# A change to a kernel

A Trainium2 kernel in raw Bass. Each change is traced through the code before it is run; then its result is given, and at the end why.

## The inputs

The reference program's inputs, by name, type and shape:

~~~text
L0_attn_x: float32 [8, 1024, 256]
L0_attn_w_qkv: float32 [768, 256]
L0_attn_w_proj: float32 [256, 256]
L0_attn_b_proj: float32 [256]
L0_ffn_gate_w: float32 [16, 256]
L0_ffn_gate_b: float32 [16]
L0_ffn_We1: float32 [16, 256, 128]
L0_ffn_be1: float32 [16, 128]
L0_ffn_We2: float32 [16, 128, 256]
L0_ffn_be2: float32 [16, 256]
L0_ffn_We3: float32 [16, 256, 128]
L0_ffn_be3: float32 [16, 128]
L0_ffn_ws1: float32 [256, 256]
L0_ffn_bs1: float32 [256]
L0_ffn_ws2: float32 [256, 256]
L0_ffn_bs2: float32 [256]
L0_ffn_ws3: float32 [256, 256]
L0_ffn_bs3: float32 [256]
~~~

## The kernel

This version passes the check below. Parts that the changes do not touch are left out, as marked.

~~~python
from contextlib import ExitStack
import numpy as np
import concourse.bass as bass
from concourse import mybir
FP32, BF16 = mybir.dt.float32, mybir.dt.bfloat16
I32, U32 = mybir.dt.int32, mybir.dt.uint32
ALU, ACT, AX = mybir.AluOpType, mybir.ActivationFunctionType, mybir.AxisListType
P = 128
BATCHES, SEQ, C = 8, 1024, 256
TOKENS = BATCHES * SEQ
NT = SEQ // P
KC = C // P
E, GROUPS, INTER = 16, 4, 128
PER_GROUP = E // GROUPS
SHARED = 2 * INTER
HALF = SEQ // 2
HEADS, HD = 16, 16
# ... lines 18 to 24 stand in the diff
SPARE_TILES = TILES - 2 * TOKENS // P
XG_ROWS = SPARE + SPARE_TILES * P
TQ = P * 2
# ... lines 28 to 34 stand in the diff
    def __init__(self, k, q=0, n=4):
        self.k, self.q, self.n = k, q, n
    def __add__(self, d):
        return At(self.k + d, self.q, self.n)
    def times(self, m, d=0):
        if isinstance(self.q, int):
            return m * (self.n * self.q + self.k) + d
        return self.q * (m * self.n) + (m * self.k + d)
    def slot(self, n):
        return self.k % n
    def turn(self, n, m, d=0):
        if isinstance(self.q, int):
            return m * ((self.n * self.q + self.k) // n) + d
        return self.q * (m * (self.n // n)) + (m * (self.k // n) + d)
def wait(eng, sem, count):
    if not isinstance(count, int) or count > 0:
        eng.wait_ge(sem, count)
def apart(eng, passed):
    eng.sem_inc(passed, 1)
class Chain:
    def __init__(self, eng, sem, base=0, passed=None):
        self.eng, self.sem, self.base, self.n, self.passed = eng, sem, base, 0, passed
    def did(self, ins):
        self.n += 1
        ins.then_inc(self.sem, 1)
    def settle(self):
        self.eng.wait_ge(self.sem, self.base + self.n)
        if self.passed is not None:
            apart(self.eng, self.passed)
    def then(self, ins):
        self.did(ins)
        self.settle()
def allocate(nc, ctx):
    m = Names()
    def sb(name, shape, dt=FP32):
        return ctx.enter_context(nc.sbuf_tensor(name, shape, dt))
# ... lines 71 to 79 stand in the diff
    m.ws3 = sb("ws3", [P, KC, SHARED])
# ... lines 81 to 85 left out
    m.ident = sb("ident", [P, P])
    m.ones3 = sb("ones3", [P, P], BF16)
    m.ones_b = sb("ones_b", [P, P], BF16)
    m.before = sb("before", [P, P], BF16)
    m.rev = sb("rev", [P, E])
    m.earlier = sb("earlier", [P, GROUPS, GROUPS])
    m.region0 = sb("region0", [P, E])
    m.part = sb("part", [P, 1])
    m.tile_no = sb("tile_no", [P, 2])
# ... lines 95 to 97 left out
    m.pad = sb("pad", [P, ROW])
    m.rows = sb("rows", [P, 2 * NT * ROW])
    m.xnT = sb("xnT", [P, KC, SEQ])
    m.work = sb("work", [P, 4 * HALF])
# ... lines 102 to 111 left out
    m.rr = sb("rr", [P, 2, NT])
# ... lines 113 to 116 left out
    m.pr = sb("pr", [P, NT, E])
    m.sc = sb("sc", [P, NT, E])
    m.ms = sb("ms", [P, NT, E])
# ... lines 120 to 127 stand in the diff
    m.mn = sb("mn", [P, NT * GROUPS, 1])
# ... lines 129 to 131 left out
    m.gt = sb("gt", [P, NT, GROUPS, GROUPS])
# ... lines 133 to 139 stand in the diff
    m.carry = sb("carry", [P, E])
# ... lines 141 to 149 left out
    m.tabr = sb("tabr", [P, 2])
# ... lines 151 to 160 stand in the diff
    m.v_sb = sb("v_sb", [P, 2, KC, P + 1])
# ... lines 162 to 168 stand in the diff
    m.yl = m.rows[:, 0:2 * NT * C].rearrange("p (k n) -> p k n", k=2)
    m.yl2 = m.w13[:, 0:2 * NT * C].rearrange("p (k n) -> p k n", k=2)
# ... lines 171 to 184 stand in the diff
    m.passed = sem("waits_passed")
    made, loaded, split, bounced, zeroed = (sem(n) for n in (
        "setup_pool_steps", "bias_loaded", "bias_split", "bias_bounced", "rows_zeroed"))
    chain_s = sem("setup_dve_steps")
# ... lines 189 to 206 stand in the diff
                          d.x.rearrange("b (p j) c -> b p (j c)", p=P)[0]).then_inc(m.x_in, 16)
            for dst, src in m.loads:
                act.dma_start(dst, src).then_inc(m.weights_in, 16)
        @block.vector
# ... lines 211 to 217 stand in the diff
            nc.vector.tensor_copy(parts[:, 1], bias_r).then_inc(split, 1)
            dve.wait_ge(split, 2)
            ch.then(nc.vector.tensor_tensor(bias_f, bias_r, parts[:, 1], ALU.subtract))
            nc.vector.tensor_copy(parts[:, 2], bias_f).then_inc(split, 1)
# ... lines 222 to 224 left out
        def _(pool):
            ch = Chain(pool, made)
            small = dict(allow_small_or_imprecise_dtypes=True)
            ch.did(nc.gpsimd.memset(m.ident[:], 0.0))
            ch.did(nc.gpsimd.memset(m.ones3[:], 0.0))
            ch.did(nc.gpsimd.memset(m.before[:], 0.0))
            ch.did(nc.gpsimd.memset(m.earlier[:], 0.0))
            ch.did(nc.gpsimd.memset(m.head_mask[:], 1.0))
# ... lines 233 to 238 stand in the diff
            ch.did(nc.gpsimd.iota(m.tile_no[:], [[P, 2]], base=0, channel_multiplier=1, **small))
            ch.settle()
            ch.did(nc.gpsimd.affine_select(out=m.ident[:], in_=m.ident[:], compare_op=ALU.not_equal, fill=1.0,
                                           base=0, pattern=[[-1, P]], channel_multiplier=1))
            ch.did(nc.gpsimd.affine_select(out=m.ones3[:], in_=m.ones3[:], compare_op=ALU.is_ge, fill=1.0,
                                           base=-3, pattern=[[0, P]], channel_multiplier=1))
            ch.did(nc.gpsimd.affine_select(out=m.before[:], in_=m.before[:], compare_op=ALU.is_ge, fill=1.0,
                                           base=0, pattern=[[-1, P]], channel_multiplier=1))
            ch.did(nc.gpsimd.affine_select(out=m.earlier[:], in_=m.earlier[:], compare_op=ALU.is_ge, fill=1.0,
                                           base=0, pattern=[[-1, GROUPS], [1, GROUPS]], channel_multiplier=0))
            hm = m.head_mask[:].rearrange("p (h d) -> p h d", d=HD)
            ch.did(nc.gpsimd.affine_select(out=hm, in_=hm, compare_op=ALU.is_ge, fill=0.0, base=0,
# ... lines 251 to 258 stand in the diff
            ch.did(nc.gpsimd.affine_select(out=m.head_of[:], in_=m.head_of[:], compare_op=ALU.is_ge, fill=0.0,
# ... lines 260 to 266 stand in the diff
    s.rstd_ready = sem(f"rstd_ready{layer}")
# ... lines 268 to 281 left out
    s.y_added = sem(f"y_added{layer}")
# ... lines 283 to 290 stand in the diff
    s.meta_steps = sem(f"meta_steps{layer}")
    s.meta_written = sem(f"meta_written{layer}")
    scattered = [sem(f"scattered{layer}_{h}") for h in range(2)]
    padded = sem(f"padded{layer}")
    if layer == 0:
        x_in, weights_in, loads = m.x_in, m.weights_in, m.loads
        later_in, spare_out = sem("later_weights_in"), sem("spare_out")
    xT_ps, logits_ps, rank_ps = m.bank[0:2], m.bank[2], m.bank[3]
    h1_ps, h3_ps = m.bank[4:6], m.bank[6:8]
    y_ps = [logits_ps[:, C:2 * C], rank_ps[:, C:2 * C]]
    logits = logits_ps[:, 0:NT * E].rearrange("p (i e) -> p i e", e=E)
    ranks = rank_ps[:, 0:(NT + 1) * E].rearrange("p (i e) -> p i e", e=E)
    def batches(eng, body):
        body(At(0, n=2))
        body(At(1, n=2))
# ... lines 306 to 309 left out
        body(At(BATCHES - 1, n=2))
    def is_last(b):
# ... lines 312 to 318 stand in the diff
            with sp.Fori(1, BATCHES) as b:
                sp.dma_start(m.xres[:, bass.ds(b, 1), :, :].rearrange("p b j c -> p (b j c)"),
                             xv[bass.ds(b, 1)].rearrange("b p n -> (b p) n")).then_inc(x_in, 16)
                sp.wait_ge(x_in, b * 16 + 16)
                apart(sp, m.passed)
            for dst, src in later:
                sp.dma_start(dst, src).then_inc(later_in, 16)
            for i in range(SPARE_TILES):
                sp.dma_start(d.xg[SPARE + i * P:SPARE + (i + 1) * P, :], m.pad[:]).then_inc(spare_out, 16)
# ... lines 328 to 331 left out
        def _(sp):
# ... lines 333 to 342 left out
        def _(pe):
            def transpose(b, g):
                pe.wait_ge(s.xn_ready, b.times(1, 1))
                for c in range(KC):
                    n = g * KC + c
                    wait(pe, s.xT_copied, b.times(4, n - 1))
                    for j in range(4):
                        last = nc.tensor.transpose(xT_ps[n % 2][:, j * P:(j + 1) * P],
                                                   m.xs[b.slot(2)][:, 4 * g + j, c * P:(c + 1) * P], m.ident[:])
                    last.then_inc(s.xT_ready, 1)
            def gate(b):
                pe.wait_ge(s.xT_copied, b.times(4, 4))
                wait(pe, s.y_added, b.times(NT, -1))
                for i in range(NT):
                    for c in range(KC):
                        last = nc.tensor.matmul(logits_ps[:, i * E:(i + 1) * E], m.xnT[:, c, i * P:(i + 1) * P],
                                                m.gate_w[:, c, :], start=c == 0, stop=c == KC - 1)
                last.then_inc(s.logits_ready, 1)
            def up(b, u):
                g, mi = divmod(u, 2)
                wait(pe, s.gated_ready, b.times(4, u - 1))
                for ws, bank, ready in ((m.ws1, h1_ps[mi], s.h1_ready), (m.ws3, h3_ps[mi], s.h3_ready)):
                    for c in range(KC):
                        last = nc.tensor.matmul(bank[:], ws[:, c, mi * P:(mi + 1) * P],
                                                m.xnT[:, c, g * HALF:(g + 1) * HALF],
                                                start=c == 0, stop=c == KC - 1)
                    last.then_inc(ready, 1)
            def down(b, g, tiles=range(NT // 2)):
                pe.wait_ge(s.gated_ready, b.times(4, 2 * g + 2))
                pe.wait_ge(s.shift_ready, b.times(1, 1))
                for t in tiles:
                    if t == 1:
                        wait(pe, s.rank_read, b.times(1, 1 if g or is_last(b) else 0))
                    wait(pe, s.y_added, b.times(NT, 4 * g + t - 1))
# ... lines 377 to 383 stand in the diff
                wait(pe, s.rank_read, b.times(1))
                wait(pe, s.y_added, b.times(NT, 0 if is_last(b) else 4))
# ... lines 386 to 400 left out
            transpose(At(0, n=2), 0)
# ... lines 402 to 408 stand in the diff
                up(b, 2)
# ... lines 410 to 419 left out
                down(b, 1, range(0, 2))
# ... lines 421 to 433 stand in the diff
                act.wait_ge(s.rstd_ready, b.times(1, 1))
# ... lines 435 to 444 left out
            def silu(b, u):
                mi = u % 2
                act.wait_ge(s.h1_ready, b.times(4, u + 1))
                nc.scalar.activation(m.silu[:, mi, :], h1_ps[mi][:], ACT.Silu,
                                     bias=m.bs1[:, mi:mi + 1]).then_inc(s.silu_ready, 1)
# ... lines 450 to 466 left out
        def _(dve):
# ... lines 468 to 536 left out
            def second(b, ch):
                ch.then(nc.vector.scalar_tensor_tensor(
                    m.ms2[:].rearrange("p i e -> p (i e)"), m.chosen[:, 0].rearrange("p i e -> p (i e)"), -3e38,
                    m.ms[:].rearrange("p i e -> p (i e)"), ALU.mult, ALU.add))
# ... lines 541 to 551 stand in the diff
                ch.then(TT(m.pos[:], ranks[:, 0:NT, :], per_expert(m.carry), ALU.add))
                TT(m.carry[:], m.carry[:], ranks[:, NT, :], ALU.add).then_inc(s.rank_read, 1)
# ... lines 554 to 560 stand in the diff
            def table(ch):
# ... lines 562 to 567 left out
                a, b_, step = m.nt, m.inc_a, 1
                while step < E:
                    ch.did(nc.vector.tensor_copy(b_[:, 0:step], a[:, 0:step]))
                    ch.then(TT(b_[:, step:], a[:, step:], a[:, 0:E - step], ALU.add))
                    a, b_, step = b_, (m.inc_b if b_ is m.inc_a else m.inc_a), 2 * step
# ... lines 573 to 580 left out
                nc.vector.scalar_tensor_tensor(m.tabf[:, 2:4], m.tile_no[:], float(P), m.first[:], ALU.mult,
                                               ALU.add).then_inc(s.table_ready, 1)
            def table_rows(ch):
# ... lines 584 to 591 stand in the diff
                wait(dve, s.meta_written, b.times(1))
# ... lines 593 to 637 left out
            nc.vector.tensor_copy(m.carry[:], m.region0[:])
# ... lines 639 to 646 stand in the diff
                pool.wait_ge(s.stats_ready, b.times(1, 1))
                wait(pool, scattered[b.slot(2)], b.turn(2, 16 * 2 * NT))
# ... lines 649 to 652 left out
                nc.gpsimd.tensor_scalar(m.nmr[:], m.mr[:], -1.0, None, ALU.mult).then_inc(s.rstd_ready, 1)
            def body(b):
# ... lines 655 to 657 left out
                xs = m.xs[b.slot(2)]
                pool.wait_ge(s.xn_ready, b.times(1, 1))
# ... lines 660 to 669 stand in the diff
                for k in range(2):
                    for i in range(NT):
                        nc.gpsimd.indirect_dma_start(
                            out=d.xg, out_offset=bass.IndirectOffsetOnAxis(ap=m.slots[:, b.slot(2), k, i:i + 1], axis=0),
                            in_=xs[:, i, :], in_offset=None).then_inc(scattered[b.slot(2)], 16)
            small = dict(allow_small_or_imprecise_dtypes=True)
# ... lines 676 to 678 left out
            for h in range(2):
                pool.wait_ge(scattered[h], 16 * NT * BATCHES)
def routed_stage(nc, m, d, sem, layer):
# ... lines 682 to 820 stand in the diff
    s = Names()
    s.routed_in = sem("routed_in")
    s.combined = sem("combined")
# ... lines 824 to 843 left out
    xT_ps, kv_ps, ctx_ps, q_ps = (m.bank[2 * n:2 * n + 2] for n in range(4))
    out_ps, oT_ps, proj_ps = kv_ps, ctx_ps, q_ps
    xn = m.xn
    W = P + CH
    def batches(eng, body):
        body(At(0, n=1))
# ... lines 850 to 854 left out
    with nc.Block() as block:
# ... lines 856 to 858 left out
            def load(b):
                wait(sp, s.combined, b.times(1))
                sp.dma_start(m.yl, yv[bass.ds(b.times(1), 1)].rearrange("b p k n -> (b p) k n")
                             ).then_inc(s.routed_in, 16)
            batches(sp, load)
        @block.tensor
        def _(pe):
            def transpose(b):
                pe.wait_ge(s.a_xn_ready, b.times(1, 1))
                for n in range(4):
                    g, c = divmod(n, KC)
                    wait(pe, s.a_xT_copied, b.times(4, n - 1))
                    for j in range(4):
                        last = nc.tensor.transpose(xT_ps[n % 2][:, j * P:(j + 1) * P],
                                                   xn[:, 4 * g + j, c * P:(c + 1) * P], m.ident[:])
                    last.then_inc(s.a_xT_ready, 1)
# ... lines 875 to 904 left out
            def transpose_out(b, i):
                pe.wait_ge(s.out_scaled, b.times(NT, i + 1))
                wait(pe, s.oT_copied, b.times(NT, i - 1))
# ... lines 908 to 911 left out
            def project(b, i):
                pe.wait_ge(s.oT_copied, b.times(NT, i + 1))
                wait(pe, s.proj_added, b.times(NT, i - 1))
# ... lines 915 to 921 stand in the diff
# ... lines 922 to 941 left out
        def _(act):
# ... lines 943 to 955 left out
            def body(b):
# ... lines 957 to 974 left out
                for i in range(NT):
                    act.wait_ge(s.oT_ready, b.times(NT, i + 1))
                    wait(act, s.proj_ready, b.times(NT, i - 1))
                    nc.scalar.copy(m.oT[:, i % 2, :], oT_ps[i % 2][:, 0:C]).then_inc(s.oT_copied, 1)
# ... lines 979 to 983 left out
        def _(dve):
# ... lines 985 to 994 stand in the diff
                    last = nc.vector.bn_stats(
                        m.stat[:, i, :], m.xres[:, bass.ds(b.times(1), 1), i, :].rearrange("p b c -> p (b c)"))
                ch.did(last)
                ch.settle()
                wait(dve, s.a_rstd_ready, b.times(1))
# ... lines 1000 to 1049 left out
def final_stage(nc, m, d, sem):
    routed_in = [sem(f"f_routed_in{h}") for h in range(2)]
    added, stored, steps_s = sem("f_added"), sem("f_stored"), sem("f_steps")
    buf = [m.yl, m.yl2]
    def batches(eng, body):
        body(At(0, n=2))
        body(At(1, n=2))
# ... lines 1057 to 1059 left out
    with nc.Block() as block:
        @block.sync
        def _(sp):
            yv = d.yt.rearrange("(k b p j) c -> b p k (j c)", k=2, b=BATCHES, p=P)
            def load(b):
                wait(sp, added, b.times(1, -1))
                sp.dma_start(buf[b.slot(2)], yv[bass.ds(b.times(1), 1)].rearrange("b p k n -> (b p) k n")
                             ).then_inc(routed_in[b.slot(2)], 16)
            batches(sp, load)
# ... lines 1069 to 1079 stand in the diff
            ov = d.out.rearrange("b (p j) c -> b p (j c)", p=P)
            def store(b):
                act.wait_ge(added, b.times(1, 1))
# ... lines 1083 to 1086 left out
            act.wait_ge(stored, 16 * BATCHES)
def build(nc, drams):
# ... lines 1089 to 1092 left out
    d.w13 = drams["w13"]
    d.w2 = drams["w2"]
# ... lines 1095 to 1101 left out
    d.be13 = drams["be13"]
    d.biases = drams["biases"]
# ... lines 1104 to 1110 stand in the diff
            return ctx.enter_context(nc.semaphore(name))
# ... lines 1112 to 1125 left out
    w13 = np.concatenate([a[f + "We1"], a[f + "We3"]], axis=2)
# ... lines 1127 to 1153 left out
~~~

## The check

Each version is built for the chip and then run in the instruction-level simulator with its race detector on. The run must end, and the outputs must be finite and agree with the reference within bounds. A version can fail by a data race, a semaphore race, a deadlock, NaN or inf, wrong values, a read of memory that it has not written, or a refusal by the build. The simulator fills memory that was never written with NaN and refuses most reads of bytes that still belong to an earlier tile. The race detector takes semaphore waits and drains, with what follows from them, as order. Queue order serves between TensorE's matmuls and transposes, except in the row-tile case below; on another engine it does not order a compute instruction's write after an earlier compute instruction's read, whatever the distance. It also counts as data races, when nothing orders them, two engines on one PSUM bank and 32-partition quadrant, reads included; two matmuls from different row tiles of one tiling mode into one bank and quadrant; and two Pool instructions in which different Q7 cores both read or both write the same 16 partitions, the cores being counted from each operand's start partition. A wait on an engine's compute instruction covers its earlier compute instructions. Most reads of SBUF or PSUM bytes last written under another tensor's name are refused, padding included.

## Change 1, to the kernel above

~~~diff
--- before.py
+++ after.py
@@ -18,7 +18,7 @@
 CH = P // HD
 LN_EPS = 1e-5
 EPS = float(np.finfo(np.float32).eps)
-ROW = C + 5
+ROW = C + 2
 REGION = TOKENS + P
 TILES = 2 * TOKENS // P + E
 SPARE = E * REGION
@@ -28,7 +28,12 @@
 BE2, BS2 = 0, E * C
 BPROJ = BS2 + C
 NBIAS = BPROJ + C
+NROWS = 2 * C + E * C
+RBS2, RBPROJ, RBE13 = 0, C, 2 * C
+QUAD = 32
 SLOTS = 8
+PAIRS = TILES // 2
+PAIR_SLOTS = SLOTS // 2
 class Names:
     pass
 class At:
@@ -71,9 +76,11 @@
     m.xres = sb("xres", [P, BATCHES, NT, C])
     m.w13 = sb("w13", [P, E * KC * 2 * INTER])
     m.w2 = sb("w2", [P, E * C])
-    m.b13 = sb("b13", [P, 2 * INTER])
-    m.tile_b13 = sb("tile_b13", [P, 2, TILES])
-    m.bias_rows = sb("bias_rows", [P, NBIAS], BF16)
+    m.be2 = sb("be2", [P, E * C])
+    m.bias_rows = sb("bias_rows", [P, RBE13], BF16)
+    m.bias13 = sb("bias13", [P, C], BF16)
+    m.expert_row = sb("expert_row", [P, 1])
+    m.is_expert = sb("is_expert", [P, TILES], BF16)
     m.gate_w = sb("gate_w", [P, KC, E])
     m.gate_b = sb("gate_b", [P, E])
     m.ws1 = sb("ws1", [P, KC, SHARED])
@@ -120,8 +127,9 @@
     m.e1 = sb("e1", [P, NT, E])
     m.ms2 = sb("ms2", [P, NT, E])
     m.pos = sb("pos", [P, NT, E])
-    m.chosen = sb("chosen", [P, 2, NT, E])
-    m.prod = sb("prod", [P, 2, NT, E])
+    m.picks = sb("picks", [P, 2 * 2 * NT * E])
+    m.chosen = m.picks[:, 0:2 * NT * E].rearrange("p (k i e) -> p k i e", k=2, i=NT)
+    m.prod = m.picks[:, 2 * NT * E:4 * NT * E].rearrange("p (k i e) -> p k i e", k=2, i=NT)
     m.hi = sb("hi", [P, NT * GROUPS, 2])
     m.lo = sb("lo", [P, NT * GROUPS, 2])
     m.t1 = sb("t1", [P, NT * GROUPS, 1])
@@ -133,7 +141,7 @@
     m.eq = sb("eq", [P, NT, GROUPS, GROUPS])
     m.rk = sb("rk", [P, NT, GROUPS])
     m.cap = sb("cap", [P, NT * GROUPS])
-    m.weight = sb("weight", [P, 2, NT])
+    m.half_w = sb("half_w", [P, BATCHES, 2, NT])
     m.slot_f = sb("slot_f", [P, 2, NT])
     m.slots = sb("slots", [P, 2, 2, NT], U32)
     m.sel = sb("sel", [P, NT + 1, E], BF16)
@@ -151,10 +159,7 @@
     m.first = sb("first", [P, 2])
     m.pad_to = sb("pad_to", [P, E], I32)
     m.expert_of = sb("expert_of", [P, TILES])
-    m.is_expert = sb("is_expert", [P, TILES])
-    m.rf = sb("rf", [P, SLOTS, 2])
-    m.rw0 = sb("rw0", [P, SLOTS])
-    m.rw = sb("rw", [P, SLOTS])
+    m.rf = sb("rf", [P, SLOTS])
     m.rdest = sb("rdest", [P, SLOTS], U32)
     m.xn = sb("xn", [P, NT, C])
     m.k_sb = sb("k_sb", [P, 2, C])
@@ -162,7 +167,7 @@
     m.mix = sb("mix", [P, KC, P + CH])
     m.den = sb("den", [P, 2, KC, CH])
     m.z = sb("z", [P, 2, KC, CH])
-    m.o_sb = sb("o_sb", [P, 2, C])
+    m.o_sb = m.picks[:, :].rearrange("p (k c) -> p k c", k=2)
     m.oT = sb("oT", [P, 2, C])
     m.bank = [ctx.enter_context(nc.psum_tensor(f"bank{i}", [P, 512], FP32)) for i in range(8)]
     m.xs = [m.rows[:, h * NT * ROW:(h + 1) * NT * ROW].rearrange("p (i r) -> p i r", i=NT) for h in range(2)]
@@ -171,14 +176,14 @@
     def part(at, n, width):
         return m.rows[:, at:at + n * width].rearrange("p (n w) -> p n w", n=n)
     m.rin = part(0, SLOTS, ROW)
-    m.rT = part(SLOTS * ROW, 2, C)
-    m.rsilu = part(SLOTS * ROW + 2 * C, 2, P)
-    m.rgT = part(SLOTS * ROW + 2 * C + 2 * P, 2, P)
-    m.rw13 = part(SLOTS * ROW + 2 * C + 4 * P, 2, KC * C)
+    m.rgT = part(SLOTS * ROW, 2, 2 * P)
+    m.rT = m.work[:, 0:4 * C].rearrange("p (k n) -> p k n", k=2)
+    m.rsilu = m.work[:, 4 * C:4 * C + 4 * P].rearrange("p (k n) -> p k n", k=2)
+    m.rg = m.work[:, 4 * C + 4 * P:4 * C + 8 * P].rearrange("p (k n) -> p k n", k=2)
     m.ry = m.xn
     m.table = m.xnT[0:1, 0, 0:2 * TQ].bitcast(I32)
     m.gT = m.work[:, :].rearrange("p (g m n) -> p g m n", g=2, m=2)
-    m.silu = sb("silu", [P, 2, HALF])
+    m.silu = m.xn[:, 0:2 * HALF // C, :].rearrange("p i c -> p (i c)").rearrange("p (m n) -> p m n", m=2)
     m.qT = m.work[:, :].rearrange("p (m n) -> p m n", m=2)
     return m
 def setup_stage(nc, m, d, sem):
@@ -189,18 +194,28 @@
     m.bias_placed, m.x_in, m.weights_in = sem("bias_placed"), sem("x_in"), sem("ffn_weights_in")
     m.loads = [(m.gate_w[:], d.gate_w), (m.gate_b[:], d.gate_b), (m.ws1[:], d.ws1), (m.ws3[:], d.ws3),
                (m.ws2[:], d.ws2), (m.bs1[:], d.bs1), (m.bs3[:], d.bs3)]
-    nb = NBIAS // P
+    nb = NROWS // P
+    split_at = 2 * C // P
     bias_f, bias_r = m.xn[:, 0, 0:nb], m.xn[:, 1, 0:nb]
     parts = m.xn[:, 2, :].bitcast(BF16)[:, 0:3 * nb].rearrange("p (k n) -> p k n", k=3)
     with nc.Block() as block:
         @block.sync
         def _(sp):
-            sp.dma_start(bias_f, d.biases.rearrange("(p f) -> p f", p=P)).then_inc(loaded, 16)
+            sp.dma_start(bias_f[:, 0:split_at],
+                         d.biases[BS2:BS2 + 2 * C].rearrange("(p f) -> p f", p=P)).then_inc(loaded, 16)
+            sp.dma_start(bias_f[:, split_at:nb],
+                         d.be13.rearrange("e n -> (e n)").rearrange("(p f) -> p f", p=P)).then_inc(loaded, 16)
             sp.wait_ge(split, 3)
-            sp.dma_start(d.bias_parts.rearrange("k (p f) -> p k f", p=P), parts).then_inc(bounced, 16)
-            sp.wait_ge(bounced, 16)
-            sp.wait_ge(zeroed, 1)
-            sp.dma_start(m.bias_rows[0:3, :], d.bias_parts).then_inc(m.bias_placed, 16)
+            sp.dma_start(d.bias_parts[:, 0:RBE13].rearrange("k (p f) -> p k f", p=P),
+                         parts[:, :, 0:split_at]).then_inc(bounced, 16)
+            sp.dma_start(d.bias_parts[:, RBE13:NROWS].rearrange("k (p f) -> p k f", p=P),
+                         parts[:, :, split_at:nb]).then_inc(bounced, 16)
+            sp.wait_ge(bounced, 32)
+            sp.wait_ge(zeroed, 2)
+            sp.dma_start(m.bias_rows[0:3, :], d.bias_parts[:, 0:RBE13]).then_inc(m.bias_placed, 16)
+            for k in range(3):
+                sp.dma_start(m.bias13[k * QUAD:k * QUAD + E, :],
+                             d.bias_parts[k, RBE13:NROWS].rearrange("(e n) -> e n", e=E)).then_inc(m.bias_placed, 16)
         @block.scalar
         def _(act):
             act.dma_start(m.xres[:, 0, :, :].rearrange("p j c -> p (j c)"),
@@ -211,7 +226,8 @@
         def _(dve):
             ch = Chain(dve, chain_s)
             nc.vector.memset(m.bias_rows[:, :].bitcast(U32), 0).then_inc(zeroed, 1)
-            dve.wait_ge(loaded, 16)
+            nc.vector.memset(m.bias13[:, :].bitcast(U32), 0).then_inc(zeroed, 1)
+            dve.wait_ge(loaded, 32)
             nc.vector.tensor_copy(parts[:, 0], bias_f).then_inc(split, 1)
             dve.wait_ge(split, 1)
             ch.then(nc.vector.tensor_tensor(bias_r, bias_f, parts[:, 0], ALU.subtract))
@@ -233,6 +249,7 @@
             ch.did(nc.gpsimd.memset(m.minus_half[:], -0.5))
             ch.did(nc.gpsimd.memset(m.head_of[:], 1.0))
             ch.did(nc.gpsimd.memset(m.pad[:], 0.0))
+            ch.did(nc.gpsimd.memset(m.expert_row[:], -1.0))
             ch.did(nc.gpsimd.iota(m.rev[:], [[-1, E]], base=E, channel_multiplier=0, **small))
             ch.did(nc.gpsimd.iota(m.region0[:], [[REGION, E]], base=0, channel_multiplier=0, **small))
             ch.did(nc.gpsimd.iota(m.part[:], [[1, 1]], base=0, channel_multiplier=1, **small))
@@ -251,8 +268,13 @@
                                            pattern=[[-HD, CH], [0, HD]], channel_multiplier=1))
             ch.did(nc.gpsimd.affine_select(out=m.head_of[:], in_=m.head_of[:], compare_op=ALU.is_ge, fill=0.0,
                                            base=0, pattern=[[-HD, CH]], channel_multiplier=1))
+            for k in range(3):
+                ch.settle()
+                ch.did(nc.gpsimd.iota(m.expert_row[k * QUAD:k * QUAD + E, :], [[1, 1]], base=0, channel_multiplier=1,
+                                      **small))
+            ch.settle()
             ch.did(nc.gpsimd.memset(m.pad[:, C:C + 1], float(2 * TOKENS)))
-            ch.did(nc.gpsimd.memset(m.pad[:, C + 1:C + 3], -1.0))
+            ch.did(nc.gpsimd.memset(m.pad[:, C + 1:C + 2], -1.0))
             ch.settle()
             ch.did(nc.gpsimd.affine_select(out=hm, in_=hm, compare_op=ALU.is_ge, fill=0.0, base=HD - 1,
                                            pattern=[[HD, CH], [0, HD]], channel_multiplier=-1))
@@ -260,7 +282,7 @@
                                            base=HD - 1, pattern=[[HD, CH]], channel_multiplier=-1))
             ch.settle()
 ROUTE_STEPS = 36
-META_STEPS = 6
+META_STEPS = 5
 def ffn_route_stage(nc, m, d, sem, layer):
     s = Names()
     s.stats_ready = sem(f"stats_ready{layer}")
@@ -283,8 +305,6 @@
     s.weights_ready = sem(f"weights_ready{layer}")
     s.slots_ready = sem(f"slots_ready{layer}")
     s.pads_ready = sem(f"pads_ready{layer}")
-    s.is_expert_ready = sem(f"is_expert_ready{layer}")
-    s.tile_b13_ready = sem(f"tile_b13_ready{layer}")
     s.rows_ready = sem(f"rows_ready{layer}")
     s.table_ready = sem(f"table_ready{layer}")
     s.route_steps = sem(f"route_steps{layer}")
@@ -312,7 +332,7 @@
         return isinstance(b.q, int) and b.k == BATCHES - 1
     with nc.Block() as block:
         later = ((m.w13[:], d.w13), (m.w2[:], d.w2), (m.w_qkv[:], d.w_qkv), (m.w_proj[:], d.w_proj),
-                 (m.b13[0:E, :], d.be13))
+                 (m.be2[:], d.biases[BE2:BE2 + E * C].rearrange("(o n) -> o n", o=1).to_broadcast([P, E * C])))
         def load_all(sp):
             xv = d.x.rearrange("b (p j) c -> b p (j c)", p=P)
             sp.wait_ge(x_in, 16)
@@ -377,7 +397,7 @@
                     for mi in range(KC):
                         nc.tensor.matmul(y_ps[t % 2], m.gT[:, g, mi, t * P:(t + 1) * P],
                                          m.ws2[:, mi, :], start=mi == 0, stop=False)
-                    nc.tensor.matmul(y_ps[t % 2], m.ones3[:], m.bias_rows[:, BS2:BS2 + C],
+                    nc.tensor.matmul(y_ps[t % 2], m.ones3[:], m.bias_rows[:, RBS2:RBS2 + C],
                                      start=False, stop=True).then_inc(s.y_ready, 1)
             def rank(b):
                 pe.wait_ge(s.sel_ready, b.times(1, 1))
@@ -402,7 +422,7 @@
             transpose(At(0, n=2), 1)
             def body(b):
                 if layer == 0 and isinstance(b.q, int) and b.k == 0:
-                    pe.wait_ge(m.bias_placed, 16)
+                    pe.wait_ge(m.bias_placed, 64)
                 gate(b)
                 up(b, 0)
                 up(b, 1)
@@ -421,13 +441,6 @@
                 transpose(b + 1, 1)
                 down(b, 1, range(2, 4))
             batches(pe, body)
-            if layer == 0:
-                pe.wait_ge(later_in, 16 * len(later))
-            pe.wait_ge(s.is_expert_ready, 1)
-            for n in range(2):
-                last = nc.tensor.matmul(xT_ps[1][:, n * TILES:(n + 1) * TILES], m.b13[0:E, n * INTER:(n + 1) * INTER],
-                                        m.is_expert[0:E, :], start=True, stop=True)
-            last.then_inc(s.tile_b13_ready, 1)
         @block.scalar
         def _(act):
             def normalise(b):
@@ -541,11 +554,14 @@
                 choose(ch, m.ms2[:], m.m2, 1)
                 TT(m.sel[:, 0:NT, :], m.chosen[:, 0], m.chosen[:, 1], ALU.add).then_inc(s.sel_ready, 1)
             def weights(b, ch):
-                flat = m.prod[:].rearrange("p k i e -> p (k i) e")
+                flat = m.prod.rearrange("p k i e -> p (k i) e")
                 for k in range(2):
-                    last = TT(m.prod[:, k], m.chosen[:, k], m.pr[:], ALU.mult)
+                    last = nc.vector.scalar_tensor_tensor(
+                        m.prod[:, k].rearrange("p i e -> p (i e)"), m.chosen[:, k].rearrange("p i e -> p (i e)"), 0.5,
+                        m.pr[:].rearrange("p i e -> p (i e)"), ALU.mult, ALU.mult)
                 ch.then(last)
-                TR(m.weight[:].rearrange("p k i -> p (k i)"), flat, AX.X, ALU.add).then_inc(s.weights_ready, 1)
+                TR(m.half_w[:, bass.ds(b.times(1), 1)].rearrange("p b k i -> p (b k i)"), flat, AX.X,
+                   ALU.add).then_inc(s.weights_ready, 1)
             def slots(b, ch):
                 dve.wait_ge(s.rank_ready, b.times(1, 1))
                 dve.wait_ge(s.weights_ready, b.times(1, 1))
@@ -554,7 +570,7 @@
                 for k in range(2):
                     last = TT(m.prod[:, k], m.chosen[:, k], m.pos[:], ALU.mult)
                 ch.then(last)
-                ch.then(TR(m.slot_f[:].rearrange("p k i -> p (k i)"), m.prod[:].rearrange("p k i e -> p (k i) e"),
+                ch.then(TR(m.slot_f[:].rearrange("p k i -> p (k i)"), m.prod.rearrange("p k i e -> p (k i) e"),
                            AX.X, ALU.add))
                 nc.vector.tensor_copy(m.slots[:, b.slot(2)], m.slot_f[:]).then_inc(s.slots_ready, 1)
                 dve.wait_ge(s.rank_read, b.times(1, 1))
@@ -584,8 +600,8 @@
                 dve.wait_ge(s.rows_ready, 1)
                 nc.vector.tensor_copy(m.table, xT_ps[0][0:1, :])
                 ch.then(nc.vector.tensor_scalar(m.expert_of[:], xT_ps[0][:, 0:TILES], 1.0 / C, None, ALU.mult))
-                nc.vector.tensor_tensor(m.is_expert[:], m.expert_of[:], m.tile_no[:, 0:1].to_broadcast([P, TILES]),
-                                        ALU.is_equal).then_inc(s.is_expert_ready, 1)
+                nc.vector.tensor_tensor(m.is_expert[:], m.expert_of[:],
+                                        m.expert_row[:, 0:1].to_broadcast([P, TILES]), ALU.is_equal)
             def last_batch(b, ch):
                 group_ranks(ch)
                 group_caps(ch)
@@ -639,8 +655,6 @@
             ch.then(stats(At(0, n=2), range(NT)))
             aggregate()
             batches(dve, body)
-            dve.wait_ge(s.tile_b13_ready, 1)
-            nc.vector.tensor_copy(m.tile_b13[:].rearrange("p n t -> p (n t)"), xT_ps[1][:, 0:2 * TILES])
         @block.gpsimd
         def _(pool):
             def rstd(b, ch):
@@ -660,10 +674,8 @@
                 pool.wait_ge(s.weights_ready, b.times(1, 1))
                 apart(pool, m.passed)
                 ch.did(nc.gpsimd.tensor_copy(xs[:, :, C:C + 1], m.tok[:].rearrange("p (i o) -> p i o", o=1)))
-                ch.did(nc.gpsimd.tensor_scalar(xs[:, :, C + 1:C + 3], m.rr[:].rearrange("p k i -> p i k"),
+                ch.then(nc.gpsimd.tensor_scalar(xs[:, :, C + 1:C + 2], m.rr[:, 1:2].rearrange("p k i -> p i k"),
                                                -1.0, float(E), ALU.mult, ALU.add))
-                ch.then(nc.gpsimd.tensor_scalar(xs[:, :, C + 3:C + 5], m.weight[:].rearrange("p k i -> p i k"),
-                                                0.5, None, ALU.mult))
                 nc.gpsimd.tensor_scalar(m.tok[:], m.tok[:], float(SEQ), None, ALU.add).then_inc(s.meta_written, 1)
                 pool.wait_ge(s.slots_ready, b.times(1, 1))
                 apart(pool, m.passed)
@@ -682,139 +694,161 @@
     s = Names()
     s.rT_ready = sem(f"rT_ready{layer}")
     s.rT_copied = sem(f"rT_copied{layer}")
-    s.rw13_copied = sem(f"rw13_copied{layer}")
     s.rh_ready = sem(f"rh_ready{layer}")
     s.rsilu_ready = sem(f"rsilu_ready{layer}")
     s.rgated_ready = sem(f"rgated_ready{layer}")
+    s.rgT_ready = sem(f"rgT_ready{layer}")
+    s.rgT_copied = sem(f"rgT_copied{layer}")
     s.ry_ready = sem(f"ry_ready{layer}")
-    s.ry_scaled = sem(f"ry_scaled{layer}")
-    s.rmeta_ready = sem(f"rmeta_ready{layer}")
-    s.rmeta_steps = sem(f"rmeta_steps{layer}")
+    s.ry_biased = sem(f"ry_biased{layer}")
+    s.rflag_ready = sem(f"rflag_ready{layer}")
+    s.rdest_ready = sem(f"rdest_ready{layer}")
     rows_in = [sem(f"rows_in{layer}_{n}") for n in range(SLOTS)]
     rows_out = [sem(f"rows_out{layer}_{n}") for n in range(SLOTS)]
-    rT_ps, h_ps, y_ps = (m.bank[2 * n:2 * n + 2] for n in range(3))
-    def steps(eng, step):
-        for t in range(-1, TILES + 1):
-            step(At(t))
-    def experts_of(eng):
-        def weights_at(t):
-            _, (loaded,) = nc.values_load_multi_w_load_instructions(
-                m.table[0:1, t.k:t.k + 1], engines=(eng.engine,), min_val=0, max_val=(E - 1) * C,
-                skip_runtime_bounds_check_because="the table's making bounds them")
-            return loaded
-        return weights_at
-    def real(t):
-        return 0 <= t.k < TILES
+    rT_ps, h_ps, gT_ps, y_ps = (m.bank[2 * n:2 * n + 2] for n in range(4))
+    def real(p):
+        return 0 <= p < PAIRS
+    def experts_of(eng, p):
+        _, loaded = nc.values_load_multi_w_load_instructions(
+            m.table[0:1, 2 * p:2 * p + 2], engines=(eng.engine,), min_val=0, max_val=(E - 1) * C,
+            skip_runtime_bounds_check_because="the table's making bounds them")
+        return loaded
+    def tile_of(p, k):
+        return (2 * p + k) % SLOTS
+    def turn_of(p):
+        return 16 * (p // PAIR_SLOTS)
     with nc.Block() as block:
         @block.sync
         def _(sp):
-            def load(t):
-                wait(sp, s.rT_ready, t.times(1, 1 - SLOTS))
-                wait(sp, s.rmeta_ready, t.times(1, 1 - SLOTS))
+            for p in range(PAIRS):
+                wait(sp, s.rT_ready, p + 1 - PAIR_SLOTS)
+                wait(sp, s.rdest_ready, p + 1 - PAIR_SLOTS)
                 apart(sp, m.passed)
-                row = sp.value_load(m.table[0:1, bass.ds(t.times(1, TQ), 1)], min_val=0, max_val=XG_ROWS - P)
-                sp.dma_start(m.rin[:, t.slot(SLOTS), :], d.xg[bass.ds(row, P), :]).then_inc(rows_in[t.slot(SLOTS)], 16)
-            steps(sp, lambda t: load(t) if real(t) else None)
+                _, rows = nc.values_load_multi_w_load_instructions(
+                    m.table[0:1, TQ + 2 * p:TQ + 2 * p + 2], engines=(sp.engine,), min_val=0, max_val=XG_ROWS - P,
+                    skip_runtime_bounds_check_because="the table's making bounds them")
+                for k in range(2):
+                    sp.dma_start(m.rin[:, tile_of(p, k), :],
+                                 d.xg[bass.ds(rows[k], P), :]).then_inc(rows_in[tile_of(p, k)], 16)
         @block.tensor
         def _(pe):
-            weights_at = experts_of(pe)
-            def step(t):
-                a = t + 1
-                if real(a):
-                    pe.wait_ge(rows_in[a.slot(SLOTS)], a.turn(SLOTS, 16, 16))
-                    wait(pe, s.rT_copied, a.times(1, -1))
+            def transpose(p):
+                wait(pe, s.rT_copied, p - 1)
+                for k in range(2):
+                    pe.wait_ge(rows_in[tile_of(p, k)], turn_of(p) + 16)
                     for c in range(KC):
-                        last = nc.tensor.transpose(rT_ps[a.slot(2)][:, c * P:(c + 1) * P],
-                                                   m.rin[:, a.slot(SLOTS), c * P:(c + 1) * P], m.ident[:])
-                    last.then_inc(s.rT_ready, 1)
-                if real(t):
-                    pe.wait_ge(s.rw13_copied, t.times(1, 1))
-                    pe.wait_ge(s.rT_copied, t.times(1, 1))
-                    wait(pe, s.rgated_ready, t.times(1, -1))
-                    for n in range(2):
-                        for c in range(KC):
-                            last = nc.tensor.matmul(h_ps[t.slot(2)][:, n * P:(n + 1) * P],
-                                                    m.rw13[:, t.slot(2), c * C + n * INTER:c * C + (n + 1) * INTER],
-                                                    m.rT[:, t.slot(2), c * P:(c + 1) * P],
-                                                    start=c == 0, stop=c == KC - 1)
-                    last.then_inc(s.rh_ready, 1)
-                y = t + -1
-                if real(y):
-                    e = weights_at(y)
-                    pe.wait_ge(s.rgated_ready, y.times(1, 1))
-                    wait(pe, s.ry_scaled, y.times(1, -1))
-                    nc.tensor.matmul(y_ps[y.slot(2)][:, 0:C], m.rgT[:, y.slot(2), :],
-                                     m.w2[:, bass.ds(e, C)], start=True, stop=False)
-                    nc.tensor.matmul(y_ps[y.slot(2)][:, 0:C], m.ones3[:],
-                                     m.bias_rows[:, BE2:BE2 + E * C][:, bass.ds(e, C)],
-                                     start=False, stop=True).then_inc(s.ry_ready, 1)
-            steps(pe, step)
+                        last = nc.tensor.transpose(rT_ps[p % 2][:, (2 * k + c) * P:(2 * k + c + 1) * P],
+                                                   m.rin[:, tile_of(p, k), c * P:(c + 1) * P], m.ident[:])
+                last.then_inc(s.rT_ready, 1)
+            def transpose_gated(p):
+                pe.wait_ge(s.rgated_ready, p + 1)
+                wait(pe, s.rgT_copied, p - 1)
+                for k in range(2):
+                    last = nc.tensor.transpose(gT_ps[p % 2][:, k * P:(k + 1) * P],
+                                               m.rg[:, p % 2, k * P:(k + 1) * P], m.ident[:])
+                last.then_inc(s.rgT_ready, 1)
+            def up(p, experts):
+                pe.wait_ge(s.rT_copied, p + 1)
+                wait(pe, s.rgated_ready, p - 1)
+                for k in range(2):
+                    h = h_ps[p % 2][:, k * C:(k + 1) * C]
+                    for c in range(KC):
+                        w = m.w13[:, c * E * C:(c + 1) * E * C]
+                        nc.tensor.matmul(h, m.rT[:, p % 2, (2 * k + c) * P:(2 * k + c + 1) * P],
+                                         w[:, bass.ds(experts[k], C)], start=c == 0, stop=False)
+                    last = nc.tensor.matmul(h, m.is_expert[:, 2 * p + k:2 * p + k + 1].to_broadcast([P, P]), m.bias13[:],
+                                            start=False, stop=True)
+                last.then_inc(s.rh_ready, 1)
+            def down(p, experts):
+                pe.wait_ge(s.rgT_copied, p + 1)
+                wait(pe, s.ry_biased, 2 * (p - 1))
+                for k in range(2):
+                    nc.tensor.matmul(y_ps[p % 2][:, k * C:(k + 1) * C], m.rgT[:, p % 2, k * P:(k + 1) * P],
+                                     m.w2[:, bass.ds(experts[k], C)], start=True, stop=True
+                                     ).then_inc(s.ry_ready, 1)
+            experts = {0: experts_of(pe, 0)}
+            for p in range(-1, PAIRS + 1):
+                if real(p + 1):
+                    transpose(p + 1)
+                if real(p - 1):
+                    transpose_gated(p - 1)
+                if real(p):
+                    up(p, experts[p])
+                if real(p + 1) and p >= 0:
+                    experts[p + 1] = experts_of(pe, p + 1)
+                if real(p - 1):
+                    down(p - 1, experts[p - 1])
         @block.scalar
         def _(act):
-            weights_at = experts_of(act)
-            w13 = m.w13[:].rearrange("p (c n) -> p c n", c=KC)
-            def step(t):
-                a = t + 1
-                if real(a):
-                    act.wait_ge(s.rT_ready, a.times(1, 1))
-                    wait(act, s.rh_ready, a.times(1, -1))
-                    nc.scalar.copy(m.rT[:, a.slot(2), :], rT_ps[a.slot(2)][:, 0:C]).then_inc(s.rT_copied, 1)
-                if real(a):
-                    nc.scalar.copy(m.rw13[:, a.slot(2), :].rearrange("p (c n) -> p c n", c=KC),
-                                   w13[:, :, bass.ds(weights_at(a), C)]).then_inc(s.rw13_copied, 1)
-                if real(t):
-                    act.wait_ge(s.rh_ready, t.times(1, 1))
-                    wait(act, s.rgated_ready, t.times(1, -1))
-                    nc.scalar.activation(m.rsilu[:, t.slot(2), :], h_ps[t.slot(2)][:, 0:P], ACT.Silu,
-                                         bias=m.tile_b13[:, 0, bass.ds(t.times(1), 1)]).then_inc(s.rsilu_ready, 1)
-            steps(act, step)
+            def copy_rT(p):
+                act.wait_ge(s.rT_ready, p + 1)
+                wait(act, s.rh_ready, p - 1)
+                nc.scalar.copy(m.rT[:, p % 2, :], rT_ps[p % 2][:]).then_inc(s.rT_copied, 1)
+            def copy_gT(p):
+                act.wait_ge(s.rgT_ready, p + 1)
+                wait(act, s.ry_ready, 2 * (p - 1))
+                nc.scalar.copy(m.rgT[:, p % 2, :], gT_ps[p % 2][:, 0:2 * P]).then_inc(s.rgT_copied, 1)
+            def silu(p):
+                act.wait_ge(s.rh_ready, p + 1)
+                wait(act, s.rgated_ready, p - 1)
+                nc.scalar.activation(m.rsilu[:, p % 2, :].rearrange("p (k n) -> p k n", k=2),
+                                     h_ps[p % 2][:].rearrange("p (k u n) -> p k u n", k=2, u=2)[:, :, 0, :],
+                                     ACT.Silu).then_inc(s.rsilu_ready, 1)
+            for p in range(-1, PAIRS + 1):
+                if real(p + 1):
+                    copy_rT(p + 1)
+                if real(p - 1):
+                    copy_gT(p - 1)
+                if real(p):
+                    silu(p)
         @block.vector
         def _(dve):
-            def step(t):
-                a, y = t + 1, t + -1
-                n = a.slot(SLOTS)
-                r, flag = m.rin[:, n, :], m.rf[:, n, :]
-                ch = Chain(dve, s.rmeta_steps, a.times(2))
-                if real(a):
-                    dve.wait_ge(rows_in[n], a.turn(SLOTS, 16, 16))
-                    wait(dve, rows_out[n], a.turn(SLOTS, 16))
-                    ch.did(nc.vector.tensor_tensor(flag, r[:, C + 1:C + 3],
-                                                   m.expert_of[:, bass.ds(a.times(1), 1)].to_broadcast([P, 2]),
-                                                   ALU.is_equal))
-                if real(t):
-                    dve.wait_ge(s.rsilu_ready, t.times(1, 1))
-                    wait(dve, s.ry_ready, t.times(1, -1))
-                    nc.vector.scalar_tensor_tensor(
-                        m.rgT[:, t.slot(2), :], h_ps[t.slot(2)][:, P:2 * P], m.tile_b13[:, 1, bass.ds(t.times(1), 1)],
-                        m.rsilu[:, t.slot(2), :], ALU.add, ALU.mult).then_inc(s.rgated_ready, 1)
-                if real(a):
-                    ch.settle()
-                    nc.vector.tensor_scalar(m.rdest[:, n:n + 1], flag[:, 1:2], float(TOKENS), r[:, C:C + 1],
-                                            ALU.mult, ALU.add)
-                    ch.did(nc.vector.tensor_scalar(m.rw0[:, n:n + 1], flag[:, 0:1], r[:, C + 3:C + 4], None, ALU.mult))
-                if real(y):
-                    dve.wait_ge(s.ry_ready, y.times(1, 1))
-                    dve.wait_ge(s.rmeta_ready, y.times(1, 1))
-                    wait(dve, rows_out[y.slot(SLOTS)], y.turn(SLOTS, 16))
-                    nc.vector.tensor_scalar(m.ry[:, y.slot(SLOTS), :], y_ps[y.slot(2)][:, 0:C],
-                                            m.rw[:, y.slot(SLOTS):y.slot(SLOTS) + 1], None,
-                                            ALU.mult).then_inc(s.ry_scaled, 1)
-                if real(a):
-                    ch.settle()
-                    nc.vector.scalar_tensor_tensor(m.rw[:, n:n + 1], flag[:, 1:2], r[:, C + 4:C + 5],
-                                                   m.rw0[:, n:n + 1], ALU.mult, ALU.add).then_inc(s.rmeta_ready, 1)
-            steps(dve, step)
+            def places(p):
+                at = tile_of(p, 0)
+                rows = m.rin[:, at:at + 2, :]
+                for k in range(2):
+                    dve.wait_ge(rows_in[at + k], turn_of(p) + 16)
+                    wait(dve, rows_out[at + k], turn_of(p))
+                nc.vector.tensor_tensor(m.rf[:, at:at + 2].rearrange("p (k o) -> p k o", o=1), rows[:, :, C + 1:C + 2],
+                                        m.expert_of[:, 2 * p:2 * p + 2].rearrange("p (k o) -> p k o", o=1),
+                                        ALU.is_equal).then_inc(s.rflag_ready, 1)
+                dve.wait_ge(s.rflag_ready, p + 1)
+                nc.vector.scalar_tensor_tensor(m.rdest[:, at:at + 2].rearrange("p (k o) -> p k o", o=1),
+                                               m.rf[:, at:at + 2].rearrange("p (k o) -> p k o", o=1), float(TOKENS),
+                                               rows[:, :, C:C + 1], ALU.mult, ALU.add).then_inc(s.rdest_ready, 1)
+            def gate(p):
+                dve.wait_ge(s.rsilu_ready, p + 1)
+                wait(dve, s.rgT_ready, p - 1)
+                h = h_ps[p % 2][:].rearrange("p (k u n) -> p k u n", k=2, u=2)
+                nc.vector.tensor_tensor(m.rg[:, p % 2, :].rearrange("p (k n) -> p k n", k=2), h[:, :, 1, :],
+                                        m.rsilu[:, p % 2, :].rearrange("p (k n) -> p k n", k=2),
+                                        ALU.mult).then_inc(s.rgated_ready, 1)
+            def add_bias(p, experts):
+                for k in range(2):
+                    n = tile_of(p, k)
+                    dve.wait_ge(s.ry_ready, 2 * p + k + 1)
+                    wait(dve, rows_out[n], turn_of(p))
+                    nc.vector.tensor_tensor(m.ry[:, n, :], y_ps[p % 2][:, k * C:(k + 1) * C],
+                                            m.be2[:, bass.ds(experts[k], C)], ALU.add).then_inc(s.ry_biased, 1)
+            for p in range(-1, PAIRS + 2):
+                if real(p - 2):
+                    add_bias(p - 2, experts_of(dve, p - 2))
+                if real(p + 1):
+                    places(p + 1)
+                if real(p):
+                    gate(p)
         @block.gpsimd
         def _(pool):
-            def scatter(y):
-                pool.wait_ge(s.ry_scaled, y.times(1, 1))
-                pool.wait_ge(s.rmeta_ready, y.times(1, 1))
-                apart(pool, m.passed)
-                nc.gpsimd.indirect_dma_start(
-                    out=d.yt, out_offset=bass.IndirectOffsetOnAxis(ap=m.rdest[:, y.slot(SLOTS):y.slot(SLOTS) + 1], axis=0),
-                    in_=m.ry[:, y.slot(SLOTS), :], in_offset=None,
-                    bounds_check=2 * TOKENS - 1, oob_is_err=False).then_inc(rows_out[y.slot(SLOTS)], 16)
-            steps(pool, lambda t: scatter(t + -1) if real(t + -1) else None)
+            for p in range(PAIRS):
+                for k in range(2):
+                    n = tile_of(p, k)
+                    pool.wait_ge(s.ry_biased, 2 * p + k + 1)
+                    pool.wait_ge(s.rdest_ready, p + 1)
+                    apart(pool, m.passed)
+                    nc.gpsimd.indirect_dma_start(
+                        out=d.yt, out_offset=bass.IndirectOffsetOnAxis(ap=m.rdest[:, n:n + 1], axis=0),
+                        in_=m.ry[:, n, :], in_offset=None,
+                        bounds_check=2 * TOKENS - 1, oob_is_err=False).then_inc(rows_out[n], 16)
             for n in range(SLOTS):
                 pool.wait_ge(rows_out[n], 16 * (TILES // SLOTS))
 def attention_stage(nc, m, d, sem):
@@ -915,7 +949,7 @@
                 for c in range(KC):
                     nc.tensor.matmul(proj_ps[i % 2][:, 0:C], m.oT[:, i % 2, c * P:(c + 1) * P], m.w_proj[:, c, :],
                                      start=c == 0, stop=False)
-                nc.tensor.matmul(proj_ps[i % 2][:, 0:C], m.ones3[:], m.bias_rows[:, BPROJ:BPROJ + C],
+                nc.tensor.matmul(proj_ps[i % 2][:, 0:C], m.ones3[:], m.bias_rows[:, RBPROJ:RBPROJ + C],
                                  start=False, stop=True).then_inc(s.proj_ready, 1)
             def body(b):
                 pe.wait_ge(s.a_xT_copied, b.times(4, 4))
@@ -985,10 +1019,17 @@
             STEPS = 2 + 2 * NT
             TT = nc.vector.tensor_tensor
             def combine(b, ch):
-                x = m.xres[:, bass.ds(b.times(1), 1), :, :].rearrange("p b i c -> p (b i c)")
                 dve.wait_ge(s.routed_in, b.times(16, 16))
-                ch.then(TT(x, x, m.yl[:, 0, :], ALU.add))
-                TT(x, x, m.yl[:, 1, :], ALU.add).then_inc(s.combined, 1)
+                for k in range(2):
+                    for i in range(NT):
+                        x = m.xres[:, bass.ds(b.times(1), 1), i, :].rearrange("p b c -> p (b c)")
+                        last = nc.vector.scalar_tensor_tensor(
+                            x, m.yl[:, k, i * C:(i + 1) * C],
+                            m.half_w[:, bass.ds(b.times(1), 1), k, i:i + 1].rearrange("p b o -> p (b o)"),
+                            x, ALU.mult, ALU.add)
+                    if k == 0:
+                        ch.then(last)
+                last.then_inc(s.combined, 1)
                 dve.wait_ge(s.combined, b.times(1, 1))
                 apart(dve, m.passed)
                 for i in range(NT):
@@ -1069,11 +1110,18 @@
         @block.vector
         def _(dve):
             def body(b):
-                x = m.xres[:, bass.ds(b.times(1), 1), :, :].rearrange("p b i c -> p (b i c)")
                 y = buf[b.slot(2)]
                 dve.wait_ge(routed_in[b.slot(2)], b.turn(2, 16, 16))
-                Chain(dve, steps_s, b.times(1)).then(nc.vector.tensor_tensor(x, x, y[:, 0, :], ALU.add))
-                nc.vector.tensor_tensor(x, x, y[:, 1, :], ALU.add).then_inc(added, 1)
+                for k in range(2):
+                    for i in range(NT):
+                        x = m.xres[:, bass.ds(b.times(1), 1), i, :].rearrange("p b c -> p (b c)")
+                        last = nc.vector.scalar_tensor_tensor(
+                            x, y[:, k, i * C:(i + 1) * C],
+                            m.half_w[:, bass.ds(b.times(1), 1), k, i:i + 1].rearrange("p b o -> p (b o)"),
+                            x, ALU.mult, ALU.add)
+                    if k == 0:
+                        Chain(dve, steps_s, b.times(1)).then(last)
+                last.then_inc(added, 1)
             batches(dve, body)
         @block.scalar
         def _(act):
@@ -1104,7 +1152,7 @@
     d.out = drams["out"]
     d.xg = nc.dram_tensor("expert_rows", (XG_ROWS, ROW), FP32, kind="Internal").ap()
     d.yt = nc.dram_tensor("routed_rows", (2 * TOKENS, C), FP32, kind="Internal").ap()
-    d.bias_parts = nc.dram_tensor("bias_parts", (3, NBIAS), BF16, kind="Internal").ap()
+    d.bias_parts = nc.dram_tensor("bias_parts", (3, NROWS), BF16, kind="Internal").ap()
     with ExitStack() as ctx:
         m = allocate(nc, ctx)
         def sem(name):
~~~

### Trace

1. Hunks in order.
- `ROW` 261 to 258; new `NROWS`=4608, `RBS2`=0, `RBPROJ`=256, `RBE13`=512, `QUAD`=32, `PAIRS`=72 (`TILES`=144), `PAIR_SLOTS`=4.
- Allocation: new `be2` [P,4096] fp32, `bias13`, `expert_row`, `half_w`; `bias_rows` cut to 512; `is_expert` bf16; `chosen`, `prod`, `o_sb` become views of `picks`; `silu` a view of `xn`; `rT`, `rsilu`, `rg` in `work`; `rgT` in `rows`.
- Setup: split bias DMAs; `loaded` 32, `bounced` 32, `zeroed` 2, `bias_placed` 64; Pool fills `expert_row`; pad columns.
- `META_STEPS` 5; `is_expert_ready`, `tile_b13_ready` removed; `be2` loaded in `later`; `weights` writes `half_w`; Pool metadata shortened.
- `routed_stage` rewritten by pairs: `rT_ps` banks 0-1, `h_ps` 2-3, `gT_ps` 4-5, `y_ps` 6-7.
- `combine` and `final_stage` scale by `half_w`; `bias_parts` resized.

2. Space per partition. Added: `be2` 16384, `bias13` 512, `half_w` 512, `expert_row` 4. Freed: `b13` 1024, `tile_b13` 1152, `bias_rows` 9216-1024=8192, `is_expert` 288, `o_sb` 2048, `silu` 4096, plus `rows` 192. The total shrinks or grows by well under 1 KiB (17412 against about 17130). The full sum cannot be formed, since allocations are left out. Views fit: `work` has 2048 columns, `rT` 0:1024, `rsilu` 1024:1536, `rg` 1536:2048; `picks` 512 gives `o_sb` 2×256; `rgT` ends at 2064+512, inside 4128.

3. Setup. `nb`=36, `split_at`=4; `parts` needs 108 of 512 bf16. Two loads give `loaded` 32, two bounces give 32, two memsets give `zeroed` 2, four placements give `bias_placed` 64, each waited in full. The flat order `(p f)` is the same out and back, so `bias13` row `k*32+e` holds part k of expert e; other rows are zero. `expert_row`: memset, `ch.settle()`, then three iotas at partitions 0, 32, 64, each behind a settle. Rows outside hold -1 and never match.

4. Metadata. Pool body: `did` (token), `then` (second expert), one step fewer than before, matching 6 to 5. `rdest = flag*TOKENS + token` uses column C+1, now `rr[:,1:2]`, formerly column C+2: same value. Pad rows give 2*TOKENS, beyond `bounds_check`. `half_w` carries the 0.5. `weights` still has one `ch.then`, so `ROUTE_STEPS` holds. `combine` also keeps one `ch.then`.

5. Removed block on PE. It took `pe.wait_ge(later_in, 16 * len(later))` with it. Does anything still order `w13`, `w2`, `be2` before the routed stage? Lines 328 to 331, at the end of `load_all`, are left out; not decided here. `is_expert` is now read only in the next block.

6. PE loop, building. `experts = {0: ...}`; p=-1 transposes 0; p=0 uses `experts[0]`, loads 1; p=1 runs `down(0)`. Every key exists when used. Accumulation in `h_ps`: group k=0 finishes with its bias matmul before k=1's `start=True` clears bits; data of k=0 stays. The bf16 bias matmul with a broadcast stationary column selects three parts of expert e; acceptance of that zero step by the builder is not shown.

7. Deadlock? PE step p: transpose(p+1), transpose_gated(p-1) needs gate(p-1), up(p), down(p-1) needs `ry_biased` ≥ 2(p-2). DVE step p: add_bias(p-2), places(p+1), gate(p). add_bias(p-3) runs in DVE step p-1 and needs down(p-3) from PE step p-2. places(p+1) needs `rows_out` of pair p-3, whose add_bias ran a step earlier. SP load p needs pair p-4 transposed and placed. No cycle; final `rows_out` 16×18 matches 72/4 turns.

8. Banks `rT_ps`, `gT_ps`, `h_ps`. transpose(p) waits `rT_copied` ≥ p-1, the copy of p-2: closed. transpose_gated(p) waits `rgT_copied` ≥ p-1: closed. For `h_ps[p%2]`: ACT waits `rh_ready` after both halves, DVE waits `rsilu_ready`, up(p) waits `rgated_ready` ≥ p-1. The three engines take the bank in turn. SBUF reuse of `rT`, `rsilu`, `rg`, `rgT` is closed by `rh_ready`, `rgated_ready`, `rgT_ready`, `ry_ready` ≥ 2(p-1).

9. Bank `y_ps`. `down(p)` writes both halves into one bank: `y_ps[p % 2][:, k * C:(k + 1) * C]`, 256 fp32 each, 512 in all, each with `.then_inc(s.ry_ready, 1)`. `add_bias(p)` with k=0 waits `dve.wait_ge(s.ry_ready, 2 * p + k + 1)` = 2p+1, then reads columns 0:256. That count covers only matmul k=0. Is matmul k=1, writing columns 256:512 of the same bank on all four quadrants, ordered against this read another way? The Trainium skill, "PSUM — Partial Sum Buffer", states that different addresses in one bank and quadrant still collide, and the check counts such a pair as a race.

10. Run p=0. add_bias(0) is in DVE step 2. Before it DVE ran gate(1): waits `rsilu_ready` ≥ 2, implying up(1), and `rgT_ready` ≥ 0. places(2): `rows_in` slots 4, 5, whose load had no effective waits. On PE, step 1 is transpose(2), transpose_gated(0), up(1), then down(0). So all that DVE knows precedes down(0). `rows_out` wait is 0, skipped. Nothing places matmul k=1 before the read.

11. The other direction: matmul k=1 has only `rgT_copied` ≥ 1 and `ry_biased` ≥ -2 (skipped) ahead of it, so it does not follow the DVE read. The pair on bank 6 is unordered.

12. Middle trip, p=10: add_bias(10) follows gate(11) (up(11), transpose_gated(9)) and places(12), whose load waited `rT_ready` ≥ 9 and whose `rows_out` concerns pair 8. down(10) is issued after up(11). Again uncovered. Last trip, p=71: add_bias(71) in step 73 follows add_bias(70); the wait for 143 again covers only k=0. The gap recurs on all 72 pairs. The old code read after one increment on the last matmul of the bank. The reverse reuse is closed: down(p) waits `ry_biased` ≥ 2(p-1), both reads of p-2.

13. Remaining. `rf` rewrite at places(p+4) follows `rows_out`, hence `rdest_ready`. `silu` in `xn` meets setup's `bias_f` only across blocks. `o_sb` users are left out. In `combine`, the NT slices are disjoint and k=1 follows `ch.then(last)`.

14. Weighing. The certain fault is the unordered TensorE write and VectorE read on `y_ps[0]` (bank 6) at the first pair of layer 0's routed stage; the detector goes by missing order. Whether it compares the pair when DVE happens to arrive late is covered by the same rule, since no wait gives order. Possible earlier faults are a build refusal (broadcast stationary, registers, space) or the lost `later_in` wait, neither shown by printed lines, the latter also a race. Forecast: a data race.

Verdict before the run: it fails with a data race (chance of passing: 9 in 100).

### Result

The version failed with a data race.

~~~text
PsumBankConflict: PSUM bank conflict (core 0): DVE READ(bank6) and the earlier PE WRITE(bank6) both use PSUM bank 6, partitions 0-31, and nothing orders them: the earlier instruction is PE instruction #680 and engine DVE is only synchronized with PE instructions through #679.
Prior Instruction I-4408 :  PE Matmult out=[dt.float32@bank6_set+256:[[512, 128], [1, 256]]] in=[dt.float32@w2_set:R[PE_tmp_4406][[4096, 128], [1, 256]], dt.float32@rows_set+2192:[[4128, 128], [1, 128]]] start_tensor_calc=True stop_tensor_calc=True tile_size=(128, 128) tile_position=(0, 0)  update:S[ry_ready0]++1
Current Instruction I-8718 : DVE TensorTensor out=[dt.float32@xn_set:[[2048, 128], [1, 256]]] in=[dt.float32@bank6_set:[[512, 128], [1, 256]], dt.float32@be2_set:R[DVE_tmp_8721][[4096, 128], [1, 256]]] op=AluOpType.add  update:S[ry_biased0]++1
~~~

## Trying a fix

Step 9 of the trace found it. PE #680, I-4408, is the k=1 matmul (bank6+256, `rgT` at 2192 = 2064+128); I-8718 is `add_bias(0)` with k=0, ordered only through #679, the k=0 matmul. Both reads need the pair's second count.

~~~diff
--- before.py
+++ after.py
@@ -827,5 +827,5 @@
                 for k in range(2):
                     n = tile_of(p, k)
-                    dve.wait_ge(s.ry_ready, 2 * p + k + 1)
+                    dve.wait_ge(s.ry_ready, 2 * p + 2)
                     wait(dve, rows_out[n], turn_of(p))
                     nc.vector.tensor_tensor(m.ry[:, n, :], y_ps[p % 2][:, k * C:(k + 1) * C],
~~~

Waiting for 2p+2 puts both matmuls of the pair before either read of the bank; down(p+2) already waits for both reads of pair p. The two increments of down(p) need nothing from DVE between them, so no cycle arises, and no count or space changes. The remaining risk is a fault in code that the first run did not reach: layer 1, attention, the `half_w` scaling, or final values. That risk is moderate. Chance of passing: 84 in 100.

The patched version passed the check.

The run confirms that the wait for `2 * p + 2` closes the race on bank 6, and that nothing behind it fails the check; it was not run on a chip. This cures the fault and keeps the pair layout. For k=1 the count is unchanged. For k=0 the add gives up its overlap with the k=1 matmul, which was the fault itself. One increment on the last matmul, as `up` does with `last.then_inc(s.rh_ready, 1)`, could serve too, if the counts in `add_bias` and `copy_gT` were rescaled.

## Why change 1 failed

Accesses of two engines to one PSUM bank and quadrant must be ordered, whatever the columns. The check counts this, and the Trainium skill, "PSUM — Partial Sum Buffer", states it for the chip: an overlap in time raises a collision error, and colliding reads return wrong data. Before the change each tile used only `[:, 0:C]` of its bank, and `ry_ready` rose on the last matmul into it.

The trace in hindsight. Step 9 raised the question that decides the case; steps 10 and 11 showed for p=0 that no other wait orders the pair. Step 5 rested on left-out lines, step 2 could not form the space total, and step 6 left the builder's acceptance of the broadcast stationary operand open. The failing version was built and ran, which settles space, registers and that operand for the build. The patched version also lacks the `later_in` wait on PE and passed, so the check found no race there; which wait orders those loads cannot be read from the printed lines.

To carry over. When a change packs two matmul outputs into one PSUM bank and quadrant, check that each read by another engine is ordered, before or after, with every matmul into that bank and quadrant, not only with the one that wrote the columns it reads.
